# A change to a kernel

A Trainium2 kernel in Tile for eight cores. Each change is traced through the code before it is run; then its result is given, and at the end why.

## The reference

~~~python
import numpy as np
import jax
import jax.numpy as jnp
def _softmax(x, axis=-1):
    return jax.nn.softmax(x, axis=axis)
def _gelu(x):
    return jax.nn.gelu(x, approximate=True)
def _silu(x):
    return jax.nn.silu(x)
def _sigmoid(x):
    return jax.nn.sigmoid(x)
def _layernorm(x, axis=-1, eps=1e-05):
    m = jnp.mean(x, axis=axis, keepdims=True)
    v = jnp.var(x, axis=axis, keepdims=True)
    return (x - m) / jnp.sqrt(v + eps)
def _scatter_add(tgt, idx, src, axis=0):
    return tgt.at[idx].add(src)
def _segment_sum(src, seg, n):
    return jax.ops.segment_sum(src, seg, n)
kernel_name = 'mk_prb_d1_jaxref_r8_197b30'
def setup_float32(seed: int=0):
    np.random.seed(seed)
    _w = jnp.asarray
    def _L0_attn_setup():
        import jax, jax.numpy as jnp
        import numpy as np
        import math
        HIDDEN = 128
        HEADS = 16
        HEAD_DIM = HIDDEN // HEADS
        key = jax.random.key(0)
        ks = jax.random.split(key, 7)
        B, S = (2, 256)
        scale = 1.0 / math.sqrt(HIDDEN)
        return {'x': jax.random.normal(ks[0], (B, S, HIDDEN), dtype=jnp.float32), 'Wq': jax.random.normal(ks[1], (HIDDEN, HIDDEN), dtype=jnp.float32) * scale, 'Wk': jax.random.normal(ks[2], (HIDDEN, HIDDEN), dtype=jnp.float32) * scale, 'Wv': jax.random.normal(ks[3], (HIDDEN, HIDDEN), dtype=jnp.float32) * scale, 'Wo': jax.random.normal(ks[4], (HIDDEN, HIDDEN), dtype=jnp.float32) * scale, 'quantum_phase': jax.random.normal(ks[5], (HEADS, HEAD_DIM), dtype=jnp.float32), 'quantum_amplitude': jnp.ones((HEADS, HEAD_DIM), dtype=jnp.float32)}
    _L0_attn_in = _L0_attn_setup()
    def _L0_ffn_setup():
        import jax, jax.numpy as jnp
        import numpy as np
        TOP_K = 2
        key = jax.random.key(0)
        k1, k2, k3, k4 = jax.random.split(key, 4)
        B, S, H, F, E = (2, 256, 128, 352, 8)
        hidden_states = jax.random.normal(k1, (B, S, H), dtype=jnp.float32)
        wqkv = jax.random.normal(k2, (3 * E, H), dtype=jnp.float32) * 0.02
        w1 = jax.random.normal(k3, (E, 2 * F, H), dtype=jnp.float32) * 0.02
        w2 = jax.random.normal(k4, (E, H, F), dtype=jnp.float32) * 0.02
        return {'hidden_states': hidden_states, 'wqkv': wqkv, 'w1': w1, 'w2': w2}
    _L0_ffn_in = _L0_ffn_setup()
    _d = {'L0_attn_x': _L0_attn_in['x'], 'L0_attn_Wq': _L0_attn_in['Wq'], 'L0_attn_Wk': _L0_attn_in['Wk'], 'L0_attn_Wv': _L0_attn_in['Wv'], 'L0_attn_Wo': _L0_attn_in['Wo'], 'L0_attn_quantum_phase': _L0_attn_in['quantum_phase'], 'L0_attn_quantum_amplitude': _L0_attn_in['quantum_amplitude'], 'L0_ffn_wqkv': _L0_ffn_in['wqkv'], 'L0_ffn_w1': _L0_ffn_in['w1'], 'L0_ffn_w2': _L0_ffn_in['w2']}
    _x0 = _d['L0_attn_x']
    _d['L0_attn_x'] = jax.random.normal(jax.random.fold_in(jax.random.key(0), 1), (1, 2048, 128), dtype=_x0.dtype)
    del _x0
    return _d
def reference_float32(L0_attn_x, L0_attn_Wq, L0_attn_Wk, L0_attn_Wv, L0_attn_Wo, L0_attn_quantum_phase, L0_attn_quantum_amplitude, L0_ffn_wqkv, L0_ffn_w1, L0_ffn_w2):
    def _L0_attn_ref(x, Wq, Wk, Wv, Wo, quantum_phase, quantum_amplitude):
        import jax, jax.numpy as jnp
        import numpy as np
        import math
        HIDDEN = 128
        HEADS = 16
        HEAD_DIM = HIDDEN // HEADS
        B, S, d = x.shape
        H, D = (HEADS, HEAD_DIM)
        mod = (jnp.cos(quantum_phase) * quantum_amplitude)[None, :, None, :]
        def proj(W):
            return (x @ W).reshape(B, S, H, D).transpose(0, 2, 1, 3)
        q = proj(Wq) * mod
        k = proj(Wk) * mod
        v = proj(Wv) * mod
        scores = jnp.einsum('bhid,bhjd->bhij', q, k) / math.sqrt(D)
        idx = jnp.arange(S, dtype=jnp.float32)
        cos_mat = jnp.cos(2.0 * math.pi * (idx[:, None] - idx[None, :]) / S)
        scores = scores * cos_mat
        w = jax.nn.softmax(scores, axis=-1)
        w = (w + jnp.roll(w, 1, axis=-1)) / math.sqrt(2.0)
        out = jnp.einsum('bhij,bhjd->bhid', w, v)
        out = out.transpose(0, 2, 1, 3).reshape(B, S, d)
        return out @ Wo
    def _L0_ffn_ref(hidden_states, wqkv, w1, w2):
        import jax, jax.numpy as jnp
        import numpy as np
        TOP_K = 2
        b, s, h = hidden_states.shape
        E = w1.shape[0]
        mixed = hidden_states @ wqkv.T
        q, k, v = jnp.split(mixed, 3, axis=-1)
        q = q.astype(jnp.float32)
        k = k.astype(jnp.float32)
        v = v.astype(jnp.float32)
        attn = jax.nn.softmax(q[..., :, None] * k[..., None, :], axis=-1)
        logits = jnp.einsum('bsej,bsj->bse', attn, v).reshape(-1, E)
        top_logits, idx = jax.lax.top_k(logits, TOP_K)
        scores = jax.nn.softmax(top_logits.astype(jnp.float32), axis=-1).astype(hidden_states.dtype)
        N = b * s
        x = hidden_states.reshape(N, h)
        token_ids = jnp.repeat(jnp.arange(N), TOP_K)
        expert_ids = idx.reshape(-1)
        x_rep = x[token_ids]
        out = jnp.zeros_like(x_rep)
        for e in range(E):
            h1 = x_rep @ w1[e].T
            a, g = jnp.split(h1, 2, axis=-1)
            he = jax.nn.silu(a) * g @ w2[e].T
            out = out + jnp.where((expert_ids == e)[:, None], he, jnp.zeros((), out.dtype))
        out = out * scores.reshape(-1, 1)
        combined = out.reshape(N, TOP_K, h).sum(axis=1)
        return combined.reshape(b, s, h)
    x = L0_attn_x
    xn = _layernorm(x, axis=-1)
    x = x + _L0_attn_ref(xn, L0_attn_Wq, L0_attn_Wk, L0_attn_Wv, L0_attn_Wo, L0_attn_quantum_phase, L0_attn_quantum_amplitude) + _L0_ffn_ref(xn, L0_ffn_wqkv, L0_ffn_w1, L0_ffn_w2)
    return x
_drawn_inputs = setup_float32
def setup_float32(seed=0):
    import zlib
    import numpy as np
    out = dict(_drawn_inputs(seed))
    spreads = {'L0_attn_quantum_amplitude': (1.0, 0.6)}
    factors = {'L0_attn_Wq': 3.564,
     'L0_attn_Wk': 3.18,
     'L0_attn_quantum_phase': 3.175,
     'L0_ffn_wqkv': 8.0,
     'L0_ffn_w1': 8.0,
     'L0_ffn_w2': 8.0}
    for name, (base, spread) in spreads.items():
        noise = np.random.default_rng([zlib.crc32(name.encode()), seed]).standard_normal(out[name].shape)
        drawn = base * np.exp(spread * noise) if base else spread * noise
        out[name] = jnp.asarray(drawn.astype(out[name].dtype))
    for name, factor in factors.items():
        out[name] = (out[name] * factor).astype(out[name].dtype)
    return out
def setup_inputs():
    return {k: jnp.asarray(v).astype(jnp.bfloat16) for k, v in setup_float32(0).items()}
def reference(**inputs):
    out = reference_float32(**{k: v.astype(jnp.float32) for k, v in inputs.items()})
    return jax.tree.map(lambda v: v.astype(jnp.bfloat16), out)
~~~

## The kernel

This version passes the check below.

~~~python
import contextlib
import math
import numpy as np
import ml_dtypes
import concourse.bass as bass
import concourse.tile as tile
from concourse import mybir
F32 = mybir.dt.float32
F16 = mybir.dt.float16
BF = mybir.dt.bfloat16
I32 = mybir.dt.int32
OP = mybir.AluOpType
AF = mybir.ActivationFunctionType
AX = mybir.AxisListType
CORES = ("core_a", "core_b", "hbm")
ALL = [list(range(8))]
S = 2048
T = 16
OFF = 64.0
MS = 64.0
def input_shard_spec():
    return {
        "L0_attn_Wq": (None, CORES),
        "L0_attn_Wk": (None, CORES),
        "L0_attn_Wv": (None, CORES),
        "L0_attn_quantum_phase": (CORES, None),
        "L0_attn_quantum_amplitude": (CORES, None),
        "L0_ffn_w1": (CORES, None, None),
        "L0_ffn_w2": (CORES, None, None),
    }
NB, NP = 8, 8
def bc(ap, axis, n):
    a = ap.unsqueeze(axis)
    shape = list(a.shape)
    shape[axis] = n
    return a.to_broadcast(shape)
def kernel(tc: tile.TileContext, ins: dict, outs: list) -> None:
    nc = tc.nc
    x = ins["L0_attn_x"]
    out = outs[0]
    w1, w2, wqkv = ins["L0_ffn_w1"], ins["L0_ffn_w2"], ins["L0_ffn_wqkv"]
    Wo = ins["L0_attn_Wo"]
    tok = (np.arange(128)[:, None] * T + np.arange(T)[None, :]).astype(np.float64)
    ang = 2 * np.pi * tok / S
    sel_np = np.zeros((128, 18))
    for g in range(4):
        for d in range(9):
            sel_np[32 * g + d, 9 * (g % 2) + d] = 1.0
    tri_np = np.broadcast_to(np.tril(np.ones((8, 8)), -1).reshape(1, 64), (128, 64))
    c32_np = np.concatenate([np.cos(ang), np.sin(ang), np.eye(128), sel_np, tri_np], 1).astype(np.float32)
    sh = np.zeros((128, 128))
    sh[(np.arange(128) + 1) % 128, np.arange(128)] = 1.0
    c16_np = np.concatenate([
        np.eye(128).astype(ml_dtypes.bfloat16).view(np.uint16),
        (np.eye(128) - 1.0 / 128).astype(ml_dtypes.bfloat16).view(np.uint16),
        np.eye(128).astype(np.float16).view(np.uint16),
        sh.astype(np.float16).view(np.uint16)], 1).view(ml_dtypes.bfloat16)
    d32 = nc.inline_tensor(c32_np, name="c_f32")
    d16 = nc.inline_tensor(c16_np, name="c_b16")
    dsel = nc.inline_tensor(np.eye(T, dtype=np.float32), name="c_own")
    ET = mybir.EngineType
    with contextlib.ExitStack() as es:
        P = es.enter_context(tc.sbuf_pool(name="main", bufs=1))
        WK = es.enter_context(tc.sbuf_pool(name="work", bufs=2))
        PS = es.enter_context(tc.psum_pool(name="psS", bufs=2))
        PA = es.enter_context(tc.psum_pool(name="psA", bufs=1))
        PM = es.enter_context(tc.psum_pool(name="psM", bufs=1))
        PF = es.enter_context(tc.psum_pool(name="psF", bufs=2))
        es.enter_context(tc.manual_schedule(engines={ET.PE, ET.Activation, ET.DVE, ET.SP}))
        def misc(shape, dt):
            return PM.tile(shape, dt, name="m", tag="m")
        def fbank(shape, dt):
            return PF.tile(shape, dt, name="f", tag="f")
        def warm(n, dst=None):
            if dst is None:
                dst = fbank([128, 512], F32)[:]
            while n > 0:
                w = min(n, 512)
                nc.tensor.matmul(dst[:, 0:w], lhsT=c16[:, 0:128], rhs=c16[:, 0:w], start=True, stop=True)
                n -= w
        xs = P.tile([128, T, 128], BF, name="xs")
        xv = x.rearrange("o (p t) h -> (o p) t h", t=T)
        ph = P.tile([128, 16], BF, name="ph")
        am = P.tile([128, 16], BF, name="am")
        c16 = P.tile([128, 512], BF, name="c16")
        c32 = P.tile([128, 242], F32, name="c32")
        wn = P.tile([128, 3, 16], BF, name="wn")
        nc.scalar.dma_start(out=c16[:], in_=d16[:])
        nc.scalar.dma_start(out=ph[:], in_=ins["L0_attn_quantum_phase"].rearrange("h d -> (h d)").partition_broadcast(128))
        nc.scalar.preload_act_table(AF.Sin)
        for q in range(4):
            nc.sync.dma_start(out=xs[:, 4 * q:4 * q + 4, :], in_=xv[:, 4 * q:4 * q + 4, :])
        for i, n in enumerate(("q", "k", "v")):
            nc.gpsimd.dma_start(out=wn[:, i, :], in_=ins["L0_attn_W" + n][:, :])
        nc.scalar.dma_start(out=am[:], in_=ins["L0_attn_quantum_amplitude"].rearrange("h d -> (h d)").partition_broadcast(128))
        nc.sync.dma_start(out=c32[:], in_=d32[:])
        w1n = P.tile([88, 8, 128], BF, name="w1n")
        w2n = P.tile([128, 352], BF, name="w2n")
        nc.sync.dma_start(out=w1n[:], in_=w1[0, :, :].rearrange("(c p) h -> p c h", p=88))
        nc.sync.dma_start(out=w2n[:], in_=w2[0, :, :])
        wr = P.tile([24, 128], BF, name="wr")
        nc.sync.dma_start(out=wr[:], in_=wqkv[:, :])
        wo = P.tile([128, 128], BF, name="wo")
        nc.sync.dma_start(out=wo[:], in_=Wo[:, :])
        pid = nc.sync.partition_id()
        xo = P.tile([128, 2, 128], BF, name="xo")
        nc.sync.dma_start(out=xo[:], in_=xv[:, bass.ds(pid * 2, 2), :])
        own = P.tile([128, 2, T], F32, name="own")
        nc.sync.dma_start(out=own[:], in_=dsel[bass.ds(pid * 2, 2), :].partition_broadcast(128))
        idb, cmat, idh, shm = c16[:, 0:128], c16[:, 128:256], c16[:, 256:384].bitcast(F16), c16[:, 384:512].bitcast(F16)
        cs = c32[:, 0:32].rearrange("p (a t) -> p a t", a=2)
        idf, sel, tri = c32[:, 32:160], c32[:, 160:178], c32[:, 178:242].rearrange("p (a b) -> p a b", a=8)
        KN = P.tile([128, T, 2, 32], F16, name="KN")
        QN = P.tile([128, T, 2, 2, 32], F16, name="QN")
        V = P.tile([128, T, 2, 32], F16, name="V")
        KS = P.tile([128, 2, 32], F16, name="KS")
        WS = P.tile([128, 1088], BF, name="WS")
        U32 = mybir.dt.uint32
        flat = lambda t: t[:].rearrange("p t h d -> p (t h d)").bitcast(U32)
        nc.vector.memset(flat(KN), 0)
        nc.vector.memset(QN[:].rearrange("p t r h d -> p (t r h d)").bitcast(U32), 0)
        nc.vector.memset(KS[:].rearrange("p h d -> p (h d)").bitcast(U32), 0)
        nc.vector.memset(KN[:, :, :, 0:1], MS)
        nc.gpsimd.memset(flat(V), 0)
        nc.gpsimd.memset(V[:, :, :, 8:9], 1.0)
        nc.gpsimd.memset(WS[96:128, 960:1088], 0.0)
        mo = P.tile([128, 4, 16], F32, name="mo")
        RND = 1.5 * 2.0 ** 23
        nc.vector.tensor_scalar(mo[:, 0, :], ph[:], 1.0 / (2 * math.pi), 0.25, OP.mult, OP.add)
        nc.vector.tensor_scalar(mo[:, 1, :], mo[:, 0, :], RND, -RND, OP.add, OP.add)
        nc.vector.tensor_tensor(mo[:, 2, :], mo[:, 0, :], mo[:, 1, :], OP.subtract)
        nc.scalar.activation(mo[:, 3, :], mo[:, 2, :], AF.Sin, scale=6.283185)
        xT = P.tile([128, T, 128], BF, name="xT")
        st = P.tile([128, T, 6], F32, name="st")
        def xq(q):
            pt = fbank([128, 4, 128], BF)
            for t in range(4):
                nc.tensor.transpose(pt[:, t, :], xs[:, 4 * q + t, :], idb)
            nc.scalar.copy(xT[:, 4 * q:4 * q + 4, :], pt[:])
        def stats(t0, t1):
            for t in range(t0, t1):
                nc.vector.bn_stats(st[:, t, :], xs[:, t, :])
        xq(0)
        xq(1)
        stats(0, 4)
        mod2 = P.tile([128, 2, 16], F32, name="mod2")
        nc.gpsimd.tensor_tensor(mod2[:, 0, :], mo[:, 3, :], am[:], OP.mult)
        nc.gpsimd.tensor_scalar(mod2[:, 1, :], mod2[:, 0, :], 2.0 ** -0.5, None, OP.mult)
        nc.gpsimd.tensor_scalar(mod2[:, 0, :], mod2[:, 0, :], 8.0 ** -0.25, None, OP.mult)
        stats(4, 10)
        xq(2)
        psw = misc([128, 3, 16], F32)
        nc.tensor.matmul(psw[:].rearrange("p a b -> p (a b)"), lhsT=cmat, rhs=wn[:].rearrange("p a b -> p (a b)"), start=True, stop=True)
        wc = P.tile([128, 48], F16, name="wc")
        nc.vector.tensor_tensor(wc[:, 0:32].rearrange("p (a b) -> p a b", a=2), psw[:, 0:2, :], bc(mod2[:, 0, :], 1, 2), OP.mult)
        nc.vector.tensor_tensor(wc[:, 32:48], psw[:, 2, :], mod2[:, 1, :], OP.mult)
        xq(3)
        stats(10, 16)
        nc.scalar.preload_act_table(AF.Sqrt)
        wt = PS.tile([128, 2, 1024], BF, name="wt", tag="s")
        pj = PS.tile([128, T, 64], F32, name="pj", tag="s")
        for t in range(T):
            nc.tensor.matmul(pj[:, t, 0:48], lhsT=xT[:, t, :], rhs=wc[:], start=True, stop=True)
        kq = P.tile([128, T, 16], F32, name="kq")
        nc.scalar.activation(kq[:], pj[:, :, 16:32], AF.Square)
        for c in range(8):
            nc.tensor.transpose(wt[:, 0, 88 * c:88 * c + 88], w1n[:, c, :], idb[0:88, 0:88])
        for c in range(3):
            n = 96 if c == 2 else 128
            nc.tensor.transpose(wt[0:n, 1, 128 * c:128 * c + 128], w2n[:, 128 * c:128 * c + n], idb)
        warm(3072)
        va = P.tile([128, 5, T], F32, name="va")
        nc.vector.tensor_tensor(va[:, 0, :], st[:, :, 1], st[:, :, 4], OP.subtract)
        nc.vector.tensor_tensor(va[:, 1, :], st[:, :, 2], st[:, :, 5], OP.add)
        nc.vector.scalar_tensor_tensor(va[:, 2, :], va[:, 0, :], 0.25, va[:, 0, :], OP.mult, OP.mult)
        nc.vector.tensor_scalar(va[:, 1, :], va[:, 1, :], 1.0 / 128, 1e-5, OP.mult, OP.add)
        nc.vector.tensor_tensor(va[:, 3, :], va[:, 1, :], va[:, 2, :], OP.add)
        nc.vector.reciprocal(va[:, 4, :], va[:, 3, :])
        rs = P.tile([128, T], F32, name="rs")
        nc.scalar.activation(rs[:], va[:, 4, :], AF.Sqrt)
        nc.scalar.preload_act_table(AF.Exp)
        n2 = P.tile([128, T, 2], F32, name="n2")
        nm = P.tile([128, 2], F32, name="nm")
        oh = P.tile([128, T, 2], F32, name="oh")
        nc.vector.tensor_reduce(n2[:], kq[:].rearrange("p t (h d) -> p t h d", h=2), AX.X, OP.add)
        nc.vector.tensor_tensor(n2[:], n2[:], bc(va[:, 4, :], 2, 2), OP.mult)
        nc.vector.tensor_reduce(nm[:], n2[:].rearrange("p t h -> p h t"), AX.X, OP.max)
        nc.vector.tensor_tensor(oh[:], n2[:], bc(nm[:], 1, T), OP.is_equal)
        ab = P.tile([128, 2, T], F32, name="ab")
        nc.vector.tensor_tensor(ab[:], cs, bc(rs[:], 1, 2), OP.mult)
        def rot(dst, c0, t0, n):
            for a in range(2):
                nc.vector.tensor_tensor(dst[:, t0:t0 + n, :, 1 + 8 * a:9 + 8 * a],
                                        pj[:, t0:t0 + n, c0:c0 + 16].rearrange("p t (h d) -> p t h d", h=2),
                                        bc(bc(ab[:, a, t0:t0 + n], 2, 2), 3, 8), OP.mult)
        rot(QN[:, :, 0], 0, 0, 2)
        ks = P.tile([128, T, 2, 8], F32, name="ks")
        kr = P.tile([128, 2, 8], F32, name="kr")
        oa = P.tile([128, 2, 2, T], F32, name="oa")
        ar = P.tile([128, 2, 2], F32, name="ar")
        cn = P.tile([128, 2], F32, name="cn")
        nc.vector.tensor_tensor(ks[:], pj[:, :, 16:32].rearrange("p t (h d) -> p t h d", h=2), bc(oh[:], 3, 8), OP.mult)
        nc.vector.tensor_tensor(oa[:], bc(ab[:], 1, 2), bc(oh[:].rearrange("p t h -> p h t"), 2, 2), OP.mult)
        nc.vector.tensor_reduce(kr[:], ks[:].rearrange("p t h d -> p h d t"), AX.X, OP.add)
        nc.vector.tensor_reduce(ar[:], oa[:], AX.X, OP.add)
        nc.vector.tensor_tensor(KS[:, :, 1:17].rearrange("p h (a d) -> p h a d", a=2), bc(kr[:], 2, 2), bc(ar[:], 3, 8), OP.mult)
        def qrep(t0, n):
            nc.vector.tensor_copy(QN[:, t0:t0 + n, 1], QN[:, t0:t0 + n, 0])
        def qxpose(dst, t0, eng):
            pt = misc([128, 2, 128], F16)
            for t in range(2):
                nc.tensor.transpose(pt[:, t, :], QN[:, t0 + t].rearrange("p r h d -> p (r h d)"), idh)
            eng(dst, pt[:])
        QT1 = {}
        def qt1(b):
            QT1[b] = WK.tile([128, 2, 128], F16, name="qt1", tag="qt1")
            qxpose(QT1[b][:], 2 * b, nc.scalar.copy if b == 0 else nc.vector.tensor_copy)
        qt1(0)
        warm(1024)
        WA = P.tile([128, 8, 1088], BF, name="WA")
        def share(dst, src, pat="R p f -> S p R f"):
            with tc.collective(replica_groups=ALL, shared_outs=[dst], sems=1) as cc:
                (recv,) = cc.sems
                inc = cc.remote_dma_broadcast_einops(dst, src, remote_sem=recv, repeat=pat)
                cc.wait_inc(recv, inc, acquire=[dst])
        KST = P.tile([128, 2, 128], F16, name="KST")
        nc.gpsimd.memset(KST[:].rearrange("p h c -> p (h c)").bitcast(U32), 0)
        pt = misc([128, 128], F16)
        nc.tensor.transpose(pt[0:64, :], KS[:].rearrange("p h d -> p (h d)"), idh)
        warm(512)
        for h in range(2):
            nc.vector.tensor_copy(KST[32 * h:32 * h + 32, h, :], pt[32 * h:32 * h + 32, :])
        rot(KN, 16, 0, T)
        qrep(0, 2)
        nc.scalar.copy(WS[:, 0:704], wt[:, 0, 0:704])
        nc.scalar.copy(WS[:, 704:960], wt[:, 1, 0:256])
        nc.scalar.copy(WS[0:96, 960:1088], wt[0:96, 1, 256:384])
        share(WA[:], WS[:])
        KT = P.tile([128, 8, 128], F16, name="KT")
        def ktmake(i):
            pt = fbank([128, 4, 128], F16)
            for j in range(4):
                jp = 4 * i + j
                nc.tensor.transpose(pt[:, j, :], KN[:, 2 * jp:2 * jp + 2, :, :].rearrange("p t h d -> p (t h d)"), idh)
            nc.scalar.copy(KT[:, 4 * i:4 * i + 4, :], pt[:])
        q2s = {}
        def submax(b):
            ps = misc([128, 2, 2, 128], F32)
            for t in range(2):
                nc.tensor.matmul(ps[:, t].rearrange("p h c -> p (h c)"), lhsT=QT1[b][:, t, :], rhs=KST[:].rearrange("p h c -> p (h c)"), start=True, stop=True)
            sm = WK.tile([128, 2, 2], F32, name="sm", tag="sm")
            nc.vector.tensor_reduce(sm[:], ps[:], AX.X, OP.max)
            nc.vector.tensor_scalar(QN[:, 2 * b:2 * b + 2, :, :, 0], bc(sm[:], 2, 2), OFF, -1.0 / MS, OP.add, OP.mult)
        def q2make(b):
            q2s[b] = WK.tile([128, 2, 128], F16, name="qt2", tag="qt2")
            qxpose(q2s[b][:], 2 * b, nc.vector.tensor_copy)
        submax(0)
        ktmake(0)
        ktmake(1)
        warm(1024)
        q2make(0)
        warm(512)
        rot(QN[:, :, 0], 0, 2, 14)
        qrep(2, 14)
        vr = P.tile([128, T + 1, 16], F16, name="vr")
        nc.vector.tensor_tensor(vr[:, 0:T, :], pj[:, :, 32:48], bc(rs[:], 2, 16), OP.mult)
        def vmake():
            psv = misc([128, 16], F32)
            nc.tensor.matmul(psv[:], lhsT=shm, rhs=vr[:, 0, :], start=True, stop=True)
            nc.vector.tensor_copy(vr[:, T, :], psv[:])
            for h in range(2):
                nc.vector.tensor_tensor(V[:, :, h, 0:8], vr[:, 0:T, 8 * h:8 * h + 8], vr[:, 1:T + 1, 8 * h:8 * h + 8], OP.add)
        xno = P.tile([128, 2, 128], F32, name="xno")
        mo2 = P.tile([128, 2], F32, name="mo2")
        xT32 = P.tile([128, 2, 128], F32, name="xT32")
        xTb = P.tile([128, 256], BF, name="xTb")
        wrT = P.tile([128, 24], F32, name="wrT")
        mx = P.tile([128, 2, 24], F32, name="mx")
        pe = P.tile([128, 2, 8, 8], F32, name="pe")
        pm = P.tile([128, 2, 8], F32, name="pm")
        den = P.tile([128, 2, 8], F32, name="den")
        lg = P.tile([128, 2, 8], F32, name="lg")
        rk = P.tile([128, 2, 8, 8], F32, name="rk")
        rq = P.tile([128, 2, 8, 8], F32, name="rq")
        mk = P.tile([128, 2, 8], F32, name="mk")
        top = P.tile([128, 2], F32, name="top")
        cden = P.tile([128, 2], F32, name="cden")
        cw = P.tile([128, 2, 8], F32, name="cw")
        sw = P.tile([128, 2, 2, T], F32, name="sw")
        ro = P.tile([128, 2, 2], F32, name="ro")
        def own_xn():
            nc.vector.tensor_tensor(sw[:, 0], own[:], bc(st[:, :, 1], 1, 2), OP.mult)
            nc.vector.tensor_tensor(sw[:, 1], own[:], bc(st[:, :, 4], 1, 2), OP.mult)
            nc.vector.tensor_tensor(sw[:, 0], sw[:, 0], sw[:, 1], OP.add)
            nc.vector.tensor_tensor(sw[:, 1], own[:], bc(rs[:], 1, 2), OP.mult)
            nc.vector.tensor_reduce(ro[:], sw[:], AX.X, OP.add)
            nc.vector.tensor_scalar(mo2[:], ro[:, 0, :], 0.5, None, OP.mult)
            for t in range(2):
                nc.vector.tensor_scalar(xno[:, t, :], xo[:, t, :], mo2[:, t:t + 1], ro[:, 1, t:t + 1], OP.subtract, OP.mult)
        def own_xT():
            pt = misc([128, 2, 128], F32)
            for t in range(2):
                nc.tensor.transpose(pt[:, t, :], xno[:, t, :], idf)
            nc.vector.tensor_copy(xT32[:], pt[:])
            nc.vector.tensor_copy(xTb[:], xT32[:].rearrange("p t c -> p (t c)"))
            pt = misc([128, 24], BF)
            nc.tensor.transpose(pt[:], wr[:], idb[0:24, 0:24])
            nc.vector.tensor_copy(wrT[:], pt[:])
        def router1():
            pr = misc([128, 2, 24], F32)
            for t in range(2):
                nc.tensor.matmul(pr[:, t, :], lhsT=xT32[:, t, :], rhs=wrT[:], start=True, stop=True)
            nc.vector.tensor_copy(mx[:], pr[:])
            nc.vector.tensor_tensor(pe[:], bc(mx[:, :, 0:8], 3, 8), bc(mx[:, :, 8:16], 2, 8), OP.mult)
            nc.vector.tensor_reduce(pm[:], pe[:], AX.X, OP.max)
            nc.vector.tensor_tensor(pe[:], pe[:], bc(pm[:], 3, 8), OP.subtract)
        def router2():
            nc.scalar.activation(pe[:], pe[:], AF.Exp)
        def router3():
            nc.vector.tensor_reduce(den[:], pe[:], AX.X, OP.add)
            nc.vector.reciprocal(den[:], den[:])
            nc.vector.tensor_tensor(pe[:], pe[:], bc(den[:], 3, 8), OP.mult)
            nc.vector.tensor_tensor(pe[:], pe[:], bc(mx[:, :, 16:24], 2, 8), OP.mult)
            nc.vector.tensor_reduce(lg[:], pe[:], AX.X, OP.add)
            nc.vector.tensor_tensor(rk[:], bc(lg[:], 2, 8), bc(lg[:], 3, 8), OP.is_equal)
            nc.vector.tensor_tensor(rk[:], rk[:], bc(tri, 1, 2), OP.mult)
            nc.vector.tensor_tensor(rq[:], bc(lg[:], 2, 8), bc(lg[:], 3, 8), OP.is_gt)
            nc.vector.tensor_tensor(rk[:], rk[:], rq[:], OP.add)
            nc.vector.tensor_reduce(mk[:], rk[:], AX.X, OP.add)
            nc.vector.tensor_scalar(mk[:], mk[:], 2.0, None, OP.is_lt)
            nc.vector.tensor_reduce(top[:], lg[:], AX.X, OP.max)
            nc.vector.tensor_tensor(lg[:], lg[:], bc(top[:], 2, 8), OP.subtract)
        def router4():
            nc.scalar.activation(lg[:], lg[:], AF.Exp)
        def router5():
            nc.vector.tensor_tensor(lg[:], lg[:], mk[:], OP.mult)
            nc.vector.tensor_reduce(cden[:], lg[:], AX.X, OP.add)
            nc.vector.reciprocal(cden[:], cden[:])
            nc.vector.scalar_tensor_tensor(cw[:], lg[:], 0.5, bc(cden[:], 2, 8), OP.mult, OP.mult)
        evy = P.tile([128, 8, 2, 128], BF, name="evy")
        ysend = P.tile([128, 2, 128], BF, name="ysend")
        yacc = P.tile([128, 2, 128], F32, name="yacc")
        F = {}
        def h1(dst, e, off, n):
            nc.tensor.matmul(dst, lhsT=WA[:, e, off:off + n], rhs=xTb[:], start=True, stop=True)
        def f_pe1a(e):
            pa = fbank([128, 2, 256], F32)
            warm(256, pa[:, 0, :])
            for c in range(2):
                h1(pa[:, c, :], e, 128 * c, 128)
            F[e] = dict(pa=pa)
        def f_pe1b(e):
            p2 = fbank([128, 2, 256], F32)
            h1(p2[0:96, 0, :], e, 256, 96)
            h1(p2[0:96, 1, :], e, 608, 96)
            F[e]["p2"] = p2
        def f_act1(e):
            f = F[e]
            f["th"] = WK.tile([128, 3, 256], F32, name="th", tag="th")
            nc.scalar.activation(f["th"][:, 0:2, :], f["pa"][:], AF.Tanh, scale=0.5)
        def f_act2(e):
            f = F[e]
            nc.scalar.activation(f["th"][0:96, 2, :], f["p2"][0:96, 0, :], AF.Tanh, scale=0.5)
        def f_dve1a(e):
            f = F[e]
            f["u"] = WK.tile([128, 3, 256], F32, name="u", tag="u")
            f["he"] = WK.tile([128, 3, 256], BF, name="he", tag="he")
            nc.vector.scalar_tensor_tensor(f["u"][:, 0:2, :], f["th"][:, 0:2, :], 1.0, f["pa"][:], OP.add, OP.mult)
        def f_dve1b(e):
            f = F[e]
            u, th, p2 = f["u"], f["th"], f["p2"]
            nc.vector.scalar_tensor_tensor(u[0:96, 2, :], th[0:96, 2, :], 1.0, p2[0:96, 0, :], OP.add, OP.mult)
            nc.vector.tensor_tensor(f["he"][0:96, 2, :], u[0:96, 2, :], p2[0:96, 1, :], OP.mult)
        def f_pe2(e):
            pg = fbank([128, 2, 256], F32)
            warm(256, pg[:, 0, :])
            for c in range(2):
                h1(pg[:, c, :], e, 352 + 128 * c, 128)
            F[e]["pg"] = pg
        def f_dve2(e):
            f = F[e]
            nc.vector.tensor_tensor(f["he"][:, 0:2, :], f["u"][:, 0:2, :], f["pg"][:], OP.mult)
        def f_pe3(e):
            he = F[e]["he"]
            py = misc([128, 2, 128], F32)
            for t in range(2):
                for c in range(3):
                    n = 96 if c == 2 else 128
                    nc.tensor.matmul(py[:, t, :], lhsT=he[0:n, c, 128 * t:128 * t + 128], rhs=WA[0:n, e, 704 + 128 * c:832 + 128 * c], start=(c == 0), stop=(c == 2))
            F[e]["py"] = py
        def f_dve3(e):
            py = F[e]["py"]
            for t in range(2):
                dst = ysend if e == 7 else yacc
                src = xo if e == 0 else yacc
                nc.vector.scalar_tensor_tensor(dst[:, t, :], py[:, t, :], cw[:, t, e:e + 1], src[:, t, :], OP.mult, OP.add)
        def ffn_share():
            share(evy[:].rearrange("p r t c -> p r (t c)"), ysend[:].rearrange("p t c -> p (t c)"))
        NS = NB * NP
        pts, o = {}, {}
        acc = PA.tile([128, 2, 256], F32, name="acc")
        def scores(i):
            b, k, par = i // NP, i % NP // 2, i % 2
            sc = PS.tile([128, 2, 2, 256], F32, name="sc", tag="s")
            for jj in range(2):
                for h in range(2):
                    g = 2 * par + h
                    nc.tensor.matmul(sc[:, h, jj, :], lhsT=KT[32 * g:32 * g + 32, 2 * k + jj, :], rhs=q2s[b][32 * g:32 * g + 32].rearrange("p t c -> p (t c)"), start=True, stop=True)
            return sc
        def expo(i, sc):
            pt = WK.tile([128, 2, 2, 256], BF, name="pt", tag="pt", bufs=6)
            nc.scalar.activation(pt[:], sc[:], AF.Exp)
            pts[i] = pt
        def pv2(i):
            b, k = i // NP, i % NP // 2
            for jj in range(2):
                for par in range(2):
                    for h in range(2):
                        g = 2 * par + h
                        nc.tensor.matmul(acc[32 * g:32 * g + 32, b % 2, :], lhsT=V[:, 2 * (2 * k + jj) + par, h, :], rhs=pts[i + par][:, h, jj, :], start=(k + jj == 0), stop=(k == NP // 2 - 1 and jj == 1))
        def fin1(b):
            oT = WK.tile([128, 256], F32, name="oT", tag="oT")
            nc.vector.tensor_copy(oT[:], acc[:, b % 2, :])
            o[b] = [oT]
        def fin2(b):
            oT = o[b][0]
            nat = misc([128, 2, 2, 9], F32)
            for t in range(2):
                nc.tensor.matmul(nat[:, t].rearrange("p h d -> p (h d)"), lhsT=oT[:, 128 * t:128 * t + 128], rhs=sel, start=True, stop=True)
            rl = WK.tile([128, 2, 2], F32, name="rl", tag="rl")
            lz = WK.tile([128, 2, 2], F32, name="lz", tag="lz")
            nc.vector.reciprocal(rl[:], nat[:, :, :, 8])
            nc.vector.tensor_scalar(lz[:], nat[:, :, :, 8], 0.0, 2.0 ** -28, OP.mult, OP.add)
            nc.vector.scalar_tensor_tensor(rl[:], rl[:], 2.0 ** 28, lz[:], OP.mult, OP.mult)
            on = WK.tile([128, 2, 2, 8], F16, name="on", tag="on")
            nc.vector.tensor_tensor(on[:], nat[:, :, :, 0:8], bc(rl[:], 3, 8), OP.mult)
            o[b].append(on)
        def fin3(b):
            on = o[b][1]
            po = misc([16, 2, 128], F16)
            for t in range(2):
                nc.tensor.transpose(po[:, t, :], on[:, t].rearrange("p h d -> p (h d)"), idh)
            osend = WK.tile([16, 256], F16, name="osend", tag="osend")
            nc.vector.tensor_copy(osend[:], po[:].rearrange("p t c -> p (t c)"))
            ev = P.tile([128, 256], F16, name=f"ev{b}")
            share(ev[:], osend[:], "R p f -> S (R p) f")
            o[b].append(ev)
        def fin4(b):
            ev = o[b][2]
            pf = misc([128, 2, 128], F32)
            for t in range(2):
                nc.tensor.matmul(pf[:, t, :], lhsT=ev[:, 128 * t:128 * t + 128], rhs=wo[:], start=True, stop=True)
            ot = WK.tile([128, 2, 128], BF, name="ot", tag="ot")
            nc.vector.tensor_tensor(ot[:], pf[:], evy[:, b], OP.add)
            nc.sync.dma_start(out=out.rearrange("o (p t) h -> (o p) t h", t=T)[:, 2 * b:2 * b + 2, :], in_=ot[:])
        C = {i: [] for i in range(NS + 8)}
        A = {i: [] for i in range(NS + 8)}
        M = {i: [] for i in range(NS + 8)}
        D = {i: [] for i in range(NS + 8)}
        def at(d, i, f, *a):
            d[i].append((f, a))
        for b in range(1, NB):
            i = NP * (b - 1)
            at(M, i + 1, qt1, b)
            at(M, i + 3, submax, b)
            at(M, i + 5, q2make, b)
        at(A, 0, vmake)
        at(A, 1, own_xn)
        at(M, 3, own_xT)
        at(M, 5, router1)
        at(A, 7, router2)
        at(A, 7, router3)
        at(A, 9, router4)
        at(A, 9, router5)
        P0 = 5
        for e in range(8):
            i = 2 * (P0 + 3 * e) + 1
            at(M, i, f_pe1a, e)
            at(A, i + 1, f_act1, e)
            at(D, i + 2, f_dve1a, e)
            at(M, i + 2, f_pe1b, e)
            at(A, i + 3, f_act2, e)
            at(D, i + 4, f_dve1b, e)
            at(M, i + 4, f_pe2, e)
            at(D, i + 4, f_dve2, e)
            at(M, i + (8 if e < 7 else 6), f_pe3, e)
            at(M, i + (8 if e < 7 else 6), f_dve3, e)
        at(A, 2 * (P0 + 21) + 8, ffn_share)
        for b in range(NB - 1):
            M[NP * b + 9].insert(0, (fin1, (b,)))
            at(M, NP * b + 11, fin2, b)
            at(M, NP * b + 13, fin3, b)
        for b in range(6):
            at(M, NS, fin4, b)
        def run(d, i):
            for f, a in d.get(i, []):
                f(*a)
        for i in range(NS):
            sc = scores(i)
            run(C, i)
            expo(i, sc)
            run(A, i)
            if i % 2:
                if i >= 3:
                    pv2(i - 3)
                if i < 2 * P0:
                    warm(1024)
                elif i > 2 * P0 + 47:
                    warm(768)
                run(M, i)
                run(D, i)
        pv2(NS - 2)
        fin1(7)
        fin2(7)
        fin3(7)
        for i in range(NS, NS + 8):
            run(A, i)
            run(M, i)
            run(D, i)
        fin4(6)
        fin4(7)
~~~

## The check

Each version is built for the chip and then run in the instruction-level simulator with its race detector on. The run must end, and the outputs must be finite and agree with the reference within bounds. A version can fail by a data race, a semaphore race, a deadlock, NaN or inf, wrong values, a read of memory that it has not written, or a refusal by the build. The simulator fills memory that was never written with NaN and refuses most reads of bytes that still belong to an earlier tile. Tile gives a tile its slot at its first write; tiles of one tag take their slots in the order in which the code first writes them, while other ready work may be reordered; a deadlock over slots is found when the kernel is built.

## Change 1, to the kernel above

~~~diff
--- before.py
+++ after.py
@@ -193,7 +193,7 @@
                 nc.vector.tensor_tensor(dst[:, t0:t0 + n, :, 1 + 8 * a:9 + 8 * a],
                                         pj[:, t0:t0 + n, c0:c0 + 16].rearrange("p t (h d) -> p t h d", h=2),
                                         bc(bc(ab[:, a, t0:t0 + n], 2, 2), 3, 8), OP.mult)
-        rot(QN[:, :, 0], 0, 0, 2)
+        rot(QN[:, :, 0], 0, 0, 4)
         ks = P.tile([128, T, 2, 8], F32, name="ks")
         kr = P.tile([128, 2, 8], F32, name="kr")
         oa = P.tile([128, 2, 2, T], F32, name="oa")
@@ -206,15 +206,15 @@
         nc.vector.tensor_tensor(KS[:, :, 1:17].rearrange("p h (a d) -> p h a d", a=2), bc(kr[:], 2, 2), bc(ar[:], 3, 8), OP.mult)
         def qrep(t0, n):
             nc.vector.tensor_copy(QN[:, t0:t0 + n, 1], QN[:, t0:t0 + n, 0])
-        def qxpose(dst, t0, eng):
-            pt = misc([128, 2, 128], F16)
-            for t in range(2):
+        def qxpose(dst, t0, n, eng):
+            pt = misc([128, n, 128], F16)
+            for t in range(n):
                 nc.tensor.transpose(pt[:, t, :], QN[:, t0 + t].rearrange("p r h d -> p (r h d)"), idh)
             eng(dst, pt[:])
-        QT1 = {}
-        def qt1(b):
-            QT1[b] = WK.tile([128, 2, 128], F16, name="qt1", tag="qt1")
-            qxpose(QT1[b][:], 2 * b, nc.scalar.copy if b == 0 else nc.vector.tensor_copy)
+        QT1, q2s = {}, {}
+        def qt1(k):
+            QT1[k] = WK.tile([128, 4, 128], F16, name="qt1", tag="qt1")
+            qxpose(QT1[k][:], 4 * k, 4, nc.scalar.copy if k == 0 else nc.vector.tensor_copy)
         qt1(0)
         warm(1024)
         WA = P.tile([128, 8, 1088], BF, name="WA")
@@ -223,6 +223,10 @@
                 (recv,) = cc.sems
                 inc = cc.remote_dma_broadcast_einops(dst, src, remote_sem=recv, repeat=pat)
                 cc.wait_inc(recv, inc, acquire=[dst])
+        wrT = P.tile([128, 24], F32, name="wrT")
+        pt = misc([128, 24], BF)
+        nc.tensor.transpose(pt[:], wr[:], idb[0:24, 0:24])
+        nc.scalar.copy(wrT[:], pt[:])
         KST = P.tile([128, 2, 128], F16, name="KST")
         nc.gpsimd.memset(KST[:].rearrange("p h c -> p (h c)").bitcast(U32), 0)
         pt = misc([128, 128], F16)
@@ -231,7 +235,7 @@
         for h in range(2):
             nc.vector.tensor_copy(KST[32 * h:32 * h + 32, h, :], pt[32 * h:32 * h + 32, :])
         rot(KN, 16, 0, T)
-        qrep(0, 2)
+        qrep(0, 4)
         nc.scalar.copy(WS[:, 0:704], wt[:, 0, 0:704])
         nc.scalar.copy(WS[:, 704:960], wt[:, 1, 0:256])
         nc.scalar.copy(WS[0:96, 960:1088], wt[0:96, 1, 256:384])
@@ -243,25 +247,26 @@
                 jp = 4 * i + j
                 nc.tensor.transpose(pt[:, j, :], KN[:, 2 * jp:2 * jp + 2, :, :].rearrange("p t h d -> p (t h d)"), idh)
             nc.scalar.copy(KT[:, 4 * i:4 * i + 4, :], pt[:])
-        q2s = {}
         def submax(b):
             ps = misc([128, 2, 2, 128], F32)
             for t in range(2):
-                nc.tensor.matmul(ps[:, t].rearrange("p h c -> p (h c)"), lhsT=QT1[b][:, t, :], rhs=KST[:].rearrange("p h c -> p (h c)"), start=True, stop=True)
+                nc.tensor.matmul(ps[:, t].rearrange("p h c -> p (h c)"), lhsT=QT1[b // 2][:, 2 * (b % 2) + t, :], rhs=KST[:].rearrange("p h c -> p (h c)"), start=True, stop=True)
             sm = WK.tile([128, 2, 2], F32, name="sm", tag="sm")
             nc.vector.tensor_reduce(sm[:], ps[:], AX.X, OP.max)
             nc.vector.tensor_scalar(QN[:, 2 * b:2 * b + 2, :, :, 0], bc(sm[:], 2, 2), OFF, -1.0 / MS, OP.add, OP.mult)
-        def q2make(b):
-            q2s[b] = WK.tile([128, 2, 128], F16, name="qt2", tag="qt2")
-            qxpose(q2s[b][:], 2 * b, nc.vector.tensor_copy)
+        def q2make(b, n=2):
+            q2 = WK.tile([128, 2 * n, 128], F16, name="qt2", tag=f"qt2{n}")
+            qxpose(q2[:], 2 * b, 2 * n, nc.vector.tensor_copy)
+            for j in range(n):
+                q2s[b + j] = q2[:, 2 * j:2 * j + 2, :]
         submax(0)
         ktmake(0)
         ktmake(1)
         warm(1024)
-        q2make(0)
+        q2make(0, 1)
         warm(512)
-        rot(QN[:, :, 0], 0, 2, 14)
-        qrep(2, 14)
+        rot(QN[:, :, 0], 0, 4, 12)
+        qrep(4, 12)
         vr = P.tile([128, T + 1, 16], F16, name="vr")
         nc.vector.tensor_tensor(vr[:, 0:T, :], pj[:, :, 32:48], bc(rs[:], 2, 16), OP.mult)
         def vmake():
@@ -274,7 +279,6 @@
         mo2 = P.tile([128, 2], F32, name="mo2")
         xT32 = P.tile([128, 2, 128], F32, name="xT32")
         xTb = P.tile([128, 256], BF, name="xTb")
-        wrT = P.tile([128, 24], F32, name="wrT")
         mx = P.tile([128, 2, 24], F32, name="mx")
         pe = P.tile([128, 2, 8, 8], F32, name="pe")
         pm = P.tile([128, 2, 8], F32, name="pm")
@@ -303,9 +307,6 @@
                 nc.tensor.transpose(pt[:, t, :], xno[:, t, :], idf)
             nc.vector.tensor_copy(xT32[:], pt[:])
             nc.vector.tensor_copy(xTb[:], xT32[:].rearrange("p t c -> p (t c)"))
-            pt = misc([128, 24], BF)
-            nc.tensor.transpose(pt[:], wr[:], idb[0:24, 0:24])
-            nc.vector.tensor_copy(wrT[:], pt[:])
         def router1():
             pr = misc([128, 2, 24], F32)
             for t in range(2):
@@ -418,104 +419,101 @@
                     for h in range(2):
                         g = 2 * par + h
                         nc.tensor.matmul(acc[32 * g:32 * g + 32, b % 2, :], lhsT=V[:, 2 * (2 * k + jj) + par, h, :], rhs=pts[i + par][:, h, jj, :], start=(k + jj == 0), stop=(k == NP // 2 - 1 and jj == 1))
-        def fin1(b):
-            oT = WK.tile([128, 256], F32, name="oT", tag="oT")
-            nc.vector.tensor_copy(oT[:], acc[:, b % 2, :])
+        def fin1(b, n):
+            oT = WK.tile([128, 256 * n], F32, name="oT", tag=f"oT{n}")
+            nc.vector.tensor_copy(oT[:], acc[:, b % 2:b % 2 + n, :].rearrange("p b c -> p (b c)"))
             o[b] = [oT]
-        def fin2(b):
+        def fin2(b, n):
             oT = o[b][0]
-            nat = misc([128, 2, 2, 9], F32)
-            for t in range(2):
+            nat = misc([128, 2 * n, 2, 9], F32)
+            for t in range(2 * n):
                 nc.tensor.matmul(nat[:, t].rearrange("p h d -> p (h d)"), lhsT=oT[:, 128 * t:128 * t + 128], rhs=sel, start=True, stop=True)
-            rl = WK.tile([128, 2, 2], F32, name="rl", tag="rl")
-            lz = WK.tile([128, 2, 2], F32, name="lz", tag="lz")
+            rl = WK.tile([128, 2 * n, 2], F32, name="rl", tag=f"rl{n}")
+            on = WK.tile([128, 2 * n, 2, 8], F16, name="on", tag=f"on{n}")
+            lz = WK.tile([128, 2 * n, 2], F32, name="lz", tag=f"lz{n}")
             nc.vector.reciprocal(rl[:], nat[:, :, :, 8])
             nc.vector.tensor_scalar(lz[:], nat[:, :, :, 8], 0.0, 2.0 ** -28, OP.mult, OP.add)
             nc.vector.scalar_tensor_tensor(rl[:], rl[:], 2.0 ** 28, lz[:], OP.mult, OP.mult)
-            on = WK.tile([128, 2, 2, 8], F16, name="on", tag="on")
             nc.vector.tensor_tensor(on[:], nat[:, :, :, 0:8], bc(rl[:], 3, 8), OP.mult)
             o[b].append(on)
-        def fin3(b):
+        def fin3(b, n):
             on = o[b][1]
-            po = misc([16, 2, 128], F16)
-            for t in range(2):
+            po = misc([16, 2 * n, 128], F16)
+            for t in range(2 * n):
                 nc.tensor.transpose(po[:, t, :], on[:, t].rearrange("p h d -> p (h d)"), idh)
-            osend = WK.tile([16, 256], F16, name="osend", tag="osend")
+            osend = WK.tile([16, 256 * n], F16, name="osend", tag=f"osend{n}")
             nc.vector.tensor_copy(osend[:], po[:].rearrange("p t c -> p (t c)"))
-            ev = P.tile([128, 256], F16, name=f"ev{b}")
+            ev = P.tile([128, 256 * n], F16, name=f"ev{b}")
             share(ev[:], osend[:], "R p f -> S (R p) f")
             o[b].append(ev)
-        def fin4(b):
+        def fin4(b, n):
             ev = o[b][2]
-            pf = misc([128, 2, 128], F32)
-            for t in range(2):
+            pf = fbank([128, 2 * n, 128], F32)
+            for t in range(2 * n):
                 nc.tensor.matmul(pf[:, t, :], lhsT=ev[:, 128 * t:128 * t + 128], rhs=wo[:], start=True, stop=True)
-            ot = WK.tile([128, 2, 128], BF, name="ot", tag="ot")
-            nc.vector.tensor_tensor(ot[:], pf[:], evy[:, b], OP.add)
-            nc.sync.dma_start(out=out.rearrange("o (p t) h -> (o p) t h", t=T)[:, 2 * b:2 * b + 2, :], in_=ot[:])
-        C = {i: [] for i in range(NS + 8)}
-        A = {i: [] for i in range(NS + 8)}
-        M = {i: [] for i in range(NS + 8)}
-        D = {i: [] for i in range(NS + 8)}
+            ot = WK.tile([128, 2 * n, 128], BF, name="ot", tag=f"ot{n}")
+            nc.vector.tensor_tensor(ot[:], pf[:], evy[:, b:b + n].rearrange("p r t c -> p (r t) c"), OP.add)
+            nc.sync.dma_start(out=out.rearrange("o (p t) h -> (o p) t h", t=T)[:, 2 * b:2 * b + 2 * n, :], in_=ot[:])
+        A = {i: [] for i in range(NS)}
+        M = {p: [] for p in range(NS // 2)}
+        D = {p: [] for p in range(NS // 2)}
         def at(d, i, f, *a):
             d[i].append((f, a))
-        for b in range(1, NB):
-            i = NP * (b - 1)
-            at(M, i + 1, qt1, b)
-            at(M, i + 3, submax, b)
-            at(M, i + 5, q2make, b)
-        at(A, 0, vmake)
-        at(A, 1, own_xn)
-        at(M, 3, own_xT)
-        at(M, 5, router1)
-        at(A, 7, router2)
-        at(A, 7, router3)
-        at(A, 9, router4)
-        at(A, 9, router5)
-        P0 = 5
+        FIN = [(0, 2), (2, 2), (4, 2), (6, 1), (7, 1)]
+        for b, n in FIN[:4]:
+            at(M, 4 * (b + n), fin1, b, n)
+        at(M, 0, submax, 1)
+        at(D, 0, own_xn)
+        at(M, 1, own_xT)
+        at(M, 2, q2make, 1, 1)
+        at(M, 3, router1)
+        at(A, 8, router2)
+        at(D, 4, router3)
+        at(A, 12, router4)
+        at(D, 6, router5)
+        for k in range(1, 4):
+            at(M, 8 * k - (4 if k == 1 else 8), qt1, k)
+            at(M, 8 * k - (3 if k == 1 else 5), submax, 2 * k)
+            at(M, 8 * k - (2 if k == 1 else 3), submax, 2 * k + 1)
+            at(M, 8 * k - (1 if k == 1 else 2), q2make, 2 * k)
+        for b, n in FIN[:4]:
+            at(M, 4 * (b + n) + 1, fin2, b, n)
+            at(M, 4 * (b + n) + 2, fin3, b, n)
+        P0 = 3
         for e in range(8):
-            i = 2 * (P0 + 3 * e) + 1
-            at(M, i, f_pe1a, e)
-            at(A, i + 1, f_act1, e)
-            at(D, i + 2, f_dve1a, e)
-            at(M, i + 2, f_pe1b, e)
-            at(A, i + 3, f_act2, e)
-            at(D, i + 4, f_dve1b, e)
-            at(M, i + 4, f_pe2, e)
-            at(D, i + 4, f_dve2, e)
-            at(M, i + (8 if e < 7 else 6), f_pe3, e)
-            at(M, i + (8 if e < 7 else 6), f_dve3, e)
-        at(A, 2 * (P0 + 21) + 8, ffn_share)
-        for b in range(NB - 1):
-            M[NP * b + 9].insert(0, (fin1, (b,)))
-            at(M, NP * b + 11, fin2, b)
-            at(M, NP * b + 13, fin3, b)
-        for b in range(6):
-            at(M, NS, fin4, b)
+            p = P0 + 3 * e
+            at(M, p, f_pe1a, e)
+            at(A, 2 * p + 2, f_act1, e)
+            at(D, p + 1, f_dve1a, e)
+            at(M, p + 1, f_pe1b, e)
+            at(A, 2 * p + 4, f_act2, e)
+            at(D, p + 2, f_dve1b, e)
+            at(M, p + 2, f_pe2, e)
+            at(D, p + 2, f_dve2, e)
+        for e in range(8):
+            p = P0 + 3 * e + (4 if e < 7 else 3)
+            at(M, p, f_pe3, e)
+            at(M, p, f_dve3, e)
+        at(D, P0 + 24, ffn_share)
         def run(d, i):
-            for f, a in d.get(i, []):
+            for f, a in d[i]:
                 f(*a)
         for i in range(NS):
             sc = scores(i)
-            run(C, i)
             expo(i, sc)
             run(A, i)
             if i % 2:
+                p = i // 2
                 if i >= 3:
                     pv2(i - 3)
-                if i < 2 * P0:
+                if p < P0:
                     warm(1024)
-                elif i > 2 * P0 + 47:
+                elif p >= P0 + 24:
                     warm(768)
-                run(M, i)
-                run(D, i)
+                run(M, p)
+                run(D, p)
         pv2(NS - 2)
-        fin1(7)
-        fin2(7)
-        fin3(7)
-        for i in range(NS, NS + 8):
-            run(A, i)
-            run(M, i)
-            run(D, i)
-        fin4(6)
-        fin4(7)
+        for f in (fin1, fin2, fin3):
+            f(7, 1)
+        for b, n in FIN:
+            fin4(b, n)
~~~

### Trace

1. The hunks in order.
 - `rot(QN[:, :, 0], 0, 0, 4)`: tokens 0..3 are rotated early instead of 0..1.
 - `qxpose` takes a count n; `qt1(k)` builds a 4-token tile [128,4,128] F16, tag `qt1`, through the one-slot PSUM tag `m`.
 - `wrT` and its transpose move up, with the copy now on ScalarE; `qrep(0, 4)`.
 - `submax` reads `QT1[b // 2]`; `q2make(b, n)` uses tags `qt21` and `qt22` and stores slices in `q2s`; `rot` and `qrep` cover 4..15.
 - `own_xT` loses the `wrT` part.
 - `fin1`..`fin4` take n; tags are per n; `fin4` moves from `misc` to `fbank`.
 - The schedule is rewritten: M and D are indexed by pair p, A by i; `FIN` gives groups of blocks; `P0 = 3`; C and the tail loop are removed.

2. QN coverage. Early `rot` plus `rot(…, 4, 12)` covers 0..15, and `qrep(0, 4)` plus `qrep(4, 12)` does the same for r=1. `qt1(0)` runs before `qrep(0, 4)`, so rows 64..127 of its transpose are the memset zeros. Does `submax` need them? KST is zeroed and only rows 0..63 are filled by `KST[32 * h:32 * h + 32, h, :]`, so those rows multiply zeros. `submax(0)` writes column 0 only after `qrep(0, 4)`, so the copy cannot overwrite it.

3. Query schedule. `submax(1)` is at p=0, `q2make(1,1)` at p=2 (i=5), and block 1 is first scored at i=8. k=1: `qt1` p=4, `submax` 2 and 3 at p=5 and 6, `q2make(2)` p=7 (i=15), first use i=16. k=2: 8, 11, 13, 14 (i=29), first use i=32. k=3: 16, 19, 21, 22 (i=45), first use i=48. Slots: `qt1(2)` at p=8 reuses the slot last read at p=0; `q2make(6)` at i=45 reuses the slot of blocks 2 and 3, whose last scores are at i=31. All are in order.

4. Is `q2s[b + j] = q2[:, 2 * j:2 * j + 2, :]` usable in `scores`? It is sliced by partition and merged with `"p t c -> p (t c)"`; the two tokens are adjacent, 256 contiguous F16 elements, so the moving operand keeps its shape.

5. `wrT`. `wr` is loaded by the sync DMA, `idb[0:24, 0:24]` comes from `c16`, and the BF transpose goes to a BF PSUM tile. ScalarE reads PSUM and writes F32 SBUF, which is legal. `router1` at p=3 reads the same name afterwards. The `m` slot is released by that copy before the KST transpose needs it.

6. acc. It is 2 x 256 x 4 = 2048 bytes, one bank. `fin1(0, 2)` is at p=8, i=17, after `pv2(14)`: b=1, k=3, the last of block 1. Block 1's `start` clears bits over the bank; per the Trainium skill's PSUM page it clears bits and not data, so block 0's finished half survives. Block 2 starts with `pv2(16)` at i=19, after the copy. The later groups: p=16 after `pv2(30)` (b=3), p=24 after `pv2(46)` (b=5), p=28 after `pv2(54)` (b=6). For b=7 the slice is `1:2`. Both halves are complete every time.

7. FFN slots. For e=0, p=3: `pa` at M[3], tanh at A[8], `p2` at M[4], `pa` read at D[4], tanh at A[10], `pg` at M[5] into the slot of `pa`, `p2` read at D[5]. The next `pa` at M[6] takes the slot of `p2`. Nothing waits on later code. Last trip: `pa` at 24, `pg` at 26, `f_pe3(7)` at 27, `ffn_share` at D[27]. The main loop's own `warm` calls run at p<3 and p>=27, outside the live pairs. `f_dve3(0)` at p=7 reads `cw`, finished by `router5` at D[6]; `xTb` is finished at M[1].

8. Router order: `own_xn` D[0], `own_xT` M[1], `router1` M[3], `router2` A[8] (p=4), `router3` D[4], `router4` A[12], `router5` D[6]. Each reads the previous result.

9. Finals. `nat` is 4 x 2 x 9 x 4 = 288 bytes, `po` 1024, `pf` 2048: each within one bank. `evy[:, b:b + n]` merged as (r t) matches out tokens 2b..2b+2n-1. `FIN` covers blocks 0..7 once. `fin4` allocates from `f` after all FFN pairs have been consumed. SBUF growth is a few KiB from the extra tags. PSUM stays at 4+1+1+2 = 8 banks.

10. Removed calls. The old schedule contained `at(A, 0, vmake)`, `at(A, 1, own_xn)`, the `qt1`/`submax`/`q2make` loop, the router entries, the FFN entries, `ffn_share` and the finals. Does each have a new caller? `own_xn` does, at D[0]; the router, the FFN and the finals are listed above. For `vmake`, the added lines hold none: the block runs `submax, 1`, `own_xn`, `own_xT`, `q2make`, `router1`, router2..5, the k loop, the finals and the experts.

11. Could `vmake` be called elsewhere, for example directly after its definition? The hunk that ends at `def vmake():` adds nothing after it, the next hunk begins at `mo2`, and the unchanged body between them is only the definition followed by `xno`. In the original the sole call was the removed `at` line. So `vmake` is defined and never run.

12. Consequence. The bytes of `V` are written by `nc.gpsimd.memset(flat(V), 0)` and `nc.gpsimd.memset(V[:, :, :, 8:9], 1.0)`. The line that fills the values, `V[:, :, h, 0:8]` from `vr` sums, sits inside `vmake`. No read of unwritten memory follows, since the memset covers all of V; row 16 of `vr` is unwritten but nobody reads it now. `pv2` then accumulates zeros in columns 0..7 and the softmax denominator in column 8.

13. Does that give NaN? `rl` is the reciprocal of column 8, a sum of exponentials as before, so it stays finite. `on` = 0 x `rl` = 0, `osend` and `ev` are zero, `pf` is zero, and `ot` equals `evy[:, b]`: residual plus FFN with no attention term. The reference adds `_L0_attn_ref`, whose weights sum to 2/sqrt(2) over v and whose scores are sharpened by the Wq and Wk factors, so it is not negligible against residual plus FFN. The exact bound is not printed, but a whole summand is missing at every token.

14. Weighing. The dropped `vmake` call is certain on every schedule, and it produces finite numbers. The slot, bank, order and shape checks closed, so no deadlock, race or build refusal is expected ahead of it. The forecast is a run that ends cleanly, with an output lacking the attention contribution and failing the comparison.

Verdict before the run: it gives wrong values (chance of passing: 4 in 100).

### Result

The version gave wrong values.

~~~text
AssertionError: relative error 1.877412e-01 > 2e-2
assert 0.18774120556707322 < 0.02
~~~

## Trying a fix

Steps 10 to 12 found this fault: the change drops the only `vmake` call. The message's relative error, 0.18774120556707322 against the bound of 0.02, is the attention term lost with `V[:, :, h, 0:8]` still zero. The repair must schedule `vmake` again before `pv2(0)` reads `V`.

~~~diff
--- before.py
+++ after.py
@@ -463,4 +463,5 @@
         for b, n in FIN[:4]:
             at(M, 4 * (b + n), fin1, b, n)
+        at(A, 0, vmake)
         at(M, 0, submax, 1)
         at(D, 0, own_xn)
~~~

`vmake` runs at i=0, after `vr` rows 0..15 exist and before `pv2(0)` at i=3, so `V` holds the values at its first read. Its `psv` tile takes the single `m` slot between `q2make(0, 1)` and `submax(1)`, and its own copy frees it, so no deadlock arises. The failing run already built and ended cleanly; the remaining risk is a smaller numeric fault that the missing attention masked. Chance of passing: 95 in 100.

The patched version passed the check.

The run confirms the cause and its one line: the patched version passes, so no smaller numeric fault beyond the bound was hidden behind the missing attention term. The patch cures the fault and keeps the rest of the change. It was not run on a chip. The code shows no other function whose call the change removed without adding a new one.

## Why change 1 failed

The rule comes from the code: a Python function that nothing calls emits no instructions, and a preset buffer then keeps what its memset wrote. Before the change, `at(A, 0, vmake)` protected these lines, because `run(A, 0)` filled `V` before `pv2(0)`. A chip would run the same program and also lose the attention term, though no chip run is shown.

The trace in hindsight. The forecast was right. Steps 10 and 11 decided it by listing the removed calls and finding no new caller of `vmake`; steps 12 and 13 followed the zeros to `ot`.

Step 9 is false in "SBUF growth is a few KiB". Before padding, the larger and new tiles add, per partition, 1024 bytes (`qt1`), 2048 (`qt22`), 4096 (`oT2`), 64 (`rl2`), 64 (`lz2`), 256 (`on2`), 2048 (`osend2`) and 2048 (`ot2`), which is 11648 bytes or about 11.4 KiB; `ev` stays at 4096 in total. The build accepted it.

The patched version passes with the rest of the change kept, so the slot, bank and shape doubts of steps 2 to 9 are settled for the simulator.

To carry over. When a change rewrites a kernel's schedule table, match every removed `at(...)` call with a new caller of the same function. A buffer preset by a memset turns a lost producer into wrong values (here finite, since column 8 was preset to 1.0), not a memory error.
